# A change to a kernel

A Trainium2 kernel in raw Bass. Each change is traced through the code before it is run; then its result is given, and at the end why.

## The inputs

The reference program's inputs, by name, type and shape:

~~~text
x: float32 [12500, 64]
src: int32 [400000]
dst: int32 [400000]
edge_attr_64: float32 [400000, 64]
edge_type_8: int32 [400000]
node_type_4: int32 [12500]
L0_gnn_W1: float32 [128, 64]
L0_gnn_b1: float32 [64]
L0_gnn_W2: float32 [64, 64]
L0_gnn_b2: float32 [64]
L1_gnn_u: float32 [128, 64]
L1_gnn_W1: float32 [192, 64]
L1_gnn_b1: float32 [64]
L1_gnn_W2: float32 [64, 64]
L1_gnn_b2: float32 [64]
L2_gnn_W_gc: float32 [64, 3]
L2_gnn_b_gc: float32 [1, 3]
L2_gnn_W_lin: float32 [64, 64]
L2_gnn_b_lin: float32 [64]
L3_gnn_Wk: float32 [4, 64, 64]
L3_gnn_Wq: float32 [4, 64, 64]
L3_gnn_Wv: float32 [4, 64, 64]
L3_gnn_Wa: float32 [4, 64, 64]
L3_gnn_rel_att: float32 [4, 8, 16, 16]
L3_gnn_rel_msg: float32 [4, 8, 16, 16]
L3_gnn_rel_pri: float32 [4, 8]
~~~

## The kernel

This version passes the check below. Parts that the changes do not touch are left out, as marked.

~~~python
from contextlib import ExitStack
import concourse.bass as bass
from concourse import mybir
P = 128
SUB = 5
KS = 5
COLS = SUB * KS
F = 64
NB = 7
H, HD, ET, NTY = 4, 16, 8, 4
HR = HD + 1
ROW3 = H * (HR + 1)
AGW = F + 1
KEY = F + 2
PER = 6
GRP, CHUNK = 5, 125
# ... lines 17 to 26 left out
AX = mybir.AxisListType.X
def spread(ap, n):
    return ap.unsqueeze(len(ap.shape)).broadcast_to([*ap.shape, n])
# ... lines 30 to 33 left out
class Link:
    def __init__(self, eng, sem, base):
        self.eng, self.sem, self.base, self.n = eng, sem, base, 0
    def __call__(self, ins):
        ins.then_inc(self.sem, 1)
        self.n += 1
        self.eng.wait_ge(self.sem, self.base + self.n)
def gnn_program(nc, x, src, dst, attr, etype, ntype, w, out):
# ... lines 42 to 47 left out
    NT = -(-N // P)
    NP = NT * P
    NBAT = NT // NB
# ... lines 51 to 64 left out
    tab_t = scratch("tab_t", (NP * ET, 2 * F))
# ... lines 66 to 70 left out
    with ExitStack() as ctx, ExitStack() as ctx_a, ExitStack() as ctx_e, ExitStack() as ctx_b, ExitStack() as ctx_p, ExitStack() as ctx_0, ExitStack() as ctx_1, ExitStack() as ctx_2:
        def sb(name, shape, dt=F32, stack=ctx):
            return stack.enter_context(nc.sbuf_tensor(name, shape, dt))
        def sem(name):
            return ctx.enter_context(nc.semaphore(name))
        pair = [ctx.enter_context(nc.psum_tensor(f"pair{i}", [P, 1024], F32)) for i in range(2)]
        bank = [ctx.enter_context(nc.psum_tensor(f"bank{i}", [P, 512], F32)) for i in range(4)]
# ... lines 78 to 83 left out
        ident = sb("ident", [P, P])
# ... lines 85 to 111 left out
        b1_0 = sb("b1_0", [P, F])
        b2_0 = sb("b2_0", [P, F])
        w2_0 = sb("w2_0", [P, 2, F])
        w1_1 = sb("w1_1", [P, F])
        w1u_1 = sb("w1u_1", [F, F])
        u_col = sb("u_col", [F, 1])
# ... lines 118 to 124 stand in the diff
        w_a3 = sb("w_a3", [F, NTY, F])
        w_rel = sb("w_rel", [P, ET, F])
        pri = sb("pri", [F, H, ET])
        cnt = sb("cnt", [P, NT])
        lo_of = sb("lo_of", [P, NPAIR])
        pair_i = sb("pair_i", [1, 2, NPAIR], I32)
# ... lines 131 to 163 left out
        rat = sb("rat", [F, ET, F], F32, A)
# ... lines 165 to 189 left out
        sm = sb("sm", [P, 8, NB])
# ... lines 191 to 206 left out
        ya = [sb(f"ya{i}", [P, NB, F]) for i in range(3)]
        yb = [sb(f"yb{i}", [P, NB, F]) for i in range(3)]
        sq = sb("sq", [P, NB, F])
        cT = sb("cT", [P, NB, P])
# ... lines 211 to 221 left out
        xmT = [sb(f"xmT{i}", [P, NTY // 2, P], F32, N2) for i in range(2)]
        kvT = [sb(f"kvT{i}", [P, P], F32, N2) for i in range(2)]
        trow = [sb(f"trow{i}", [P, ET, 2 * F], F32, N2) for i in range(2)]
        N2.close()
        sel = sb("sel", [P, NB, NTY, F])
        src_in = sem("sources_in")
        ids_in, w_in, x_in, oob_in = sem("ids_in"), sem("w_in"), sem("x_in"), sem("joins_in")
        pre, prep_m, wprep2, prep_x = sem("pre"), sem("prep_m"), sem("wprep2"), sem("parts_done")
        cst_c = sem("cst_c")
        cst_p, cst_v, zeroed, prep, wprep = sem("cst_p"), sem("cst_v"), sem("zeroed"), sem("prep"), sem("wprep")
        e0_z = sem("starts_zeroed")
        l_st, l_tr, l_ev, l_mm, l_a, l_b, l_ao = [sem("l_" + n) for n in
                                                 ("staged", "tr", "ev", "mm", "a", "b", "a_out")]
        l_out = [sem(f"l_b_out{i}") for i in range(2)]
        a_st, a_col, a_cnt, a_sum, a_base, a_init, a_oh, a_od, a_pos, a_prod, a_adv, a_red, a_idx, a_hist, a_pre, a_done = [
            sem("a_" + n) for n in ("staged", "key_column", "counted", "totals", "base", "start", "onehot", "onehot_dst",
                                    "ranks", "prod", "advance", "hist_step", "index", "hist", "prefix", "indices")]
        a_tab, a_end, a_ctm = sem("a_pair_tables"), sem("a_ends"), sem("a_count_sums")
        a_ld = [sem(f"a_ld{i}") for i in range(2)]
        a_sc = [sem(f"a_scat{i}") for i in range(2)]
        p_ld = [sem(f"p_block{i}") for i in range(PER)]
        p_oh, p_mm, p_ac, p_zero = [sem("p_" + n) for n in ("onehot", "sums", "added", "zeroed")]
        fr, fr_w, scat = sem("first_rows_in"), sem("first_rows_out"), sem("starts_scattered")
        b_p1, b_a, b_s, b_u, b_tr, b_h, b_msg, b_st = [
            sem("b_" + n) for n in ("open", "side", "run", "sum", "tr", "relu", "msg", "staged")]
        c_t1, c_s, c_st = sem("c_keep"), sem("c_run"), sem("c_staged")
        d_q, d_pr, d_ar, d_mp, d_m, d_dm, d_ex, d_wm, d_ta, d_acc, d_st = [
            sem("d_" + n) for n in ("side", "prod", "score", "open", "max", "diff", "exp", "wmsg",
                                    "decay", "acc", "staged")]
        g_in = [sem(f"gat_in{i}") for i in range(KS)]
        e_in = [sem(f"side_in{i}") for i in range(2)]
        r_out = [sem(f"run_out{i}") for i in range(2)]
        k_tl, k_tr, k_ev, k_fu, k_tb, k_row, k_in, k_fix, k_sc = [
            sem("k_" + n) for n in ("tails", "tr", "ev", "full", "trback", "rows", "heads_in", "heads_out", "scan")]
        prv = sem("before_in")
        n_r = [sem(f"n_rows{b}") for b in range(NBAT)]
# ... lines 258 to 272 stand in the diff
        def sides(n, t, tp):
            return 16 * n * tiles_of(tp) + t * 8 + (16 if tp == 0 else 8)
        def gathered(eng, n, t, k):
            eng.wait_ge(g_in[k], (n * T + t) * (16 * SUB) + 16 * SUB)
        def scattered(eng, t, tp):
# ... lines 278 to 295 left out
        def with_products(eng, body, products):
# ... lines 297 to 299 left out
            for first, last, more in ((2, NBAT - 1, True), (NBAT, T - 2, False)):
                with loop(eng, first, last, 2) as t:
# ... lines 302 to 314 left out
        late = [(rat[h * HD:(h + 1) * HD, :, h * HD:(h + 1) * HD], w["L3_rel_att_T"][h]) for h in range(H)]
        loads = late + [
            (w_ab[:, 0, :], W1[0:F, :]), (w_ab[:, 1, :], W1[F:2 * F, :]),
            (w2_0[0:F, 0, :], W2), (w2_0[F:P, 1, :], W2),
            (b1_0[:], wide(w["L0_gnn_b1"])), (b2_0[:], wide(w["L0_gnn_b2"])),
# ... lines 320 to 326 stand in the diff
            for i, n in enumerate(("k", "v", "q")):
                loads.append((w_kvq[ty % 2 * F:ty % 2 * F + F, ty // 2, i * F:(i + 1) * F], w[f"L3_gnn_W{n}"][ty]))
            loads.append((w_a3[:, ty, :], w["L3_gnn_Wa"][ty]))
        for h in range(H):
            loads.append((w_rel[F + h * HD:F + (h + 1) * HD, :, h * HD:(h + 1) * HD],
# ... lines 332 to 337 left out
        def _(sp):
# ... lines 339 to 342 left out
            sp.wait_ge(zeroed, ZR)
# ... lines 344 to 438 left out
                             ).then_inc(n_out[c], 16)
            with loop(sp, 0, NBAT) as b:
                table_out("1", b, tab_x2)
            edge_io("c", None, c_s, run2, F, False)
            t_rows = tab_t.rearrange("(t p e) f -> p t (e f)", p=P, e=ET)
# ... lines 444 to 450 stand in the diff
                        b = b0 + j // NB
                        sp.wait_ge(tq, b + 1)
                        sp.dma_start(node_tiles(tab_q)[:, bass.ds(b * NB, NB), :], side[:, bass.ds(b * NB, NB), :]
                                     ).then_inc(n_out["2"], 16)
            sp.wait_ge(scat, 2 * 16 * NT)
# ... lines 456 to 465 left out
        def _(pool):
            pool.memset(ident[:], 0.0).then_inc(cst_p, 1)
# ... lines 468 to 472 left out
            pool.affine_select(out=ident[:], in_=ident[:], compare_op=ALU.not_equal, fill=1.0, base=0,
# ... lines 474 to 488 left out
            def scatter(t, tp, first):
                pool.wait_ge(a_ld[tp], t * (8 * SUB) + (16 * SUB if tp == 0 else 8 * SUB))
                pool.wait_ge(a_col, t + 1)
                pool.nop(nofuse=True)
                for k in range(KS):
                    pool.wait_ge(a_idx, t * KS + (k + 1))
                    pool.nop(nofuse=True)
# ... lines 496 to 520 left out
            def gathers(c, table, width, staged, per, used):
                def body(t, tp, first):
                    pool.wait_ge(staged, (t + 1) * per)
                    pool.nop(nofuse=True)
                    for k in range(KS):
# ... lines 526 to 529 left out
                        if not first:
                            pool.wait_ge(used, t * KS + (k - 1 if c == "c" else k - KS + 1))
                            pool.nop(nofuse=True)
# ... lines 533 to 558 left out
            for b in range(NBAT):
                pool.wait_ge(tq, b + 1)
# ... lines 561 to 563 left out
            for i in range(2):
                pool.wait_ge(t_o[i], 16 + 8 * NT)
# ... lines 566 to 568 left out
        def _(act):
            act.wait_ge(zeroed, ZR)
            def stage_x(b):
                act.activation(xst[:], x_sb[:, bass.ds(b * NB, NB), :], ACT.Copy).then_inc(l_st, 1)
            def products(b, i):
                act.wait_ge(l_tr, b + 1)
                stage_x(b + 1)
                act.activation(xTs[i][:, 0:4, :], pair[0][0:F, 0:512].rearrange("p (c n) -> p c n", c=4),
                               ACT.Copy).then_inc(l_ev, 1)
                act.activation(xTs[i][:, 4:NB, :], pair[0][0:F, 512:512 + (NB - 4) * P]
                               .rearrange("p (c n) -> p c n", n=P), ACT.Copy).then_inc(l_ev, 1)
                act.wait_ge(l_mm, b + 1)
                act.wait_ge(l_out[i], b * 8 + (16 if i == 0 else 8))
                act.activation(bst[i][:], pair[1][:, 0:NB * P].rearrange("p (c n) -> p c n", n=P)[:, :, F:2 * F],
                               ACT.Copy).then_inc(l_b, 1)
            def stage_a(t, tp):
                cs = bass.ds(t * KS, KS)
                act.activation(st_sh[tp][:], s_hb[:, :, cs], ACT.Copy).then_inc(a_st, 1)
                act.activation(st_dh[tp][:], d_hi[:, :, cs], ACT.Copy).then_inc(a_st, 1)
                act.activation(st_dl[tp][:], d_lo[:, :, cs], ACT.Copy).then_inc(a_st, 1)
            def key_column(t, tp):
                act.activation(at[tp][:, :, :, AGW], src_i[:, :, bass.ds(t * KS, KS)], ACT.Copy).then_inc(a_col, 1)
# ... lines 591 to 606 left out
            def stage(c, st, index, t, tp, with_pen):
                cs = bass.ds(t * KS, KS)
                act.activation(gi[tp][:], index[:, :, cs], ACT.Copy).then_inc(st, 1)
                if not with_pen:
                    act.activation(ct[tp][:], cont[:, :, cs], ACT.Copy).then_inc(st, 1)
                else:
                    act.activation(pn[tp][:], cont[:, :, cs], ACT.Copy, bias=-FAR, scale=FAR).then_inc(st, 1)
            act.wait_ge(a_done, 1)
            stage("b", b_st, src_i, 0, 0, True)
            def phase_b(t, tp, first):
                for k in range(KS):
# ... lines 618 to 622 left out
                    act.activation(hT[q][:, 0:2, :], bank[q][:, 0:256].rearrange("p (c n) -> p c n", c=2),
                                   ACT.Relu).then_inc(b_h, 1)
                    act.activation(hT[q][0:F, 2, :], bank[q][0:F, 256:384], ACT.Relu).then_inc(b_h, 1)
# ... lines 626 to 630 left out
            def root(c, n, lane):
                act.wait_ge(n_s[c], n + 1)
                act.activation(sm[:, lane + 2, :], sm[:, lane + 1, :], ACT.Sqrt, bias=eps_c[:, 0:1], scale=1.0 / F
                               ).then_inc(n_rt[c], 1)
            def node_columns(c, m):
                for i, n, source in ((0, 4, 0), (4, NB - 4, 512)):
                    act.activation(cT[0:m, i:i + n, :], pair[0][0:m, source:source + n * P].rearrange(
                        "p (c n) -> p c n", c=n), ACT.Copy).then_inc(n_ev[c], 1)
            def hidden1(b):
                act.wait_ge(n_m["1"], hidden_made(b))
                for i, n, source in ((0, 4, 0), (4, NB - 4, 512)):
                    act.activation(hTn[0:F, i:i + n, :], pair[1][0:F, source:source + n * P].rearrange(
                        "p (c n) -> p c n", c=n), ACT.Relu, bias=c_1[:, 0:1]).then_inc(n_ev["1"], 1)
            def columns1(b):
                act.wait_ge(n_m["1"], columns_made(b))
                node_columns("1", P)
            def update1(b):
                act.wait_ge(n_m["1"], update_made(b))
                if b >= 3:
                    act.wait_ge(n_use["1"], b - 2)
                act.activation(yb[b % 3][:], bank[0][:, 0:NB * F].rearrange("p (c f) -> p c f", c=NB), ACT.Relu
                               ).then_inc(n_ev["1"], 1)
# ... lines 653 to 666 left out
            act.wait_ge(n_use["1"], NBAT)
            stage("c", c_st, src_i, 0, 0, False)
            def phase_c(t, tp, first):
                if not first:
                    act.wait_ge(c_s, t * KS)
                stage("c", c_st, src_i, t + 1, 1 - tp, False)
# ... lines 673 to 694 stand in the diff
            evac_xm(0)
            evac_kv(0)
            for n in range(NT):
# ... lines 698 to 709 stand in the diff
                for k in range(KS):
                    n = t * KS + k
                    q = (tp + k) % 2
                    act.wait_ge(d_dm, n * 2 + 2)
                    if not (first and k < 2):
# ... lines 715 to 726 left out
            def columns3(b):
                act.wait_ge(n_m["3"], b * 2 + 1)
                for i, n in ((0, 4), (4, NB - 4)):
                    act.activation(cT[0:F, i:i + n, :], bank[i // 4][0:F, 0:n * P].rearrange("p (c n) -> p c n", c=n),
                                   ACT.Copy).then_inc(n_ev["3"], 1)
# ... lines 732 to 737 left out
        def _(pe):
            def transposes(dst_pair, source, m):
                pe.nop(nofuse=True)
                for i in range(NB):
                    last = pe.transpose(dst_pair[0:m, i * P:(i + 1) * P], source[:, i, 0:m], ident[:])
                return last
            pe.wait_ge(cst_v, 3)
            pe.wait_ge(pre, 5)
            def weights():
                pe.wait_ge(wprep, 2)
                for e in range(ET):
                    last = pe.matmul(bank[0][0:F, e * F:(e + 1) * F], rat[:, e, :], rat[:, e, :], start=True, stop=True)
                last.then_inc(prep_m, 1)
                pe.matmul(bank[1][0:F, 0:1], w1u_1[:], u_col[:], start=True, stop=True).then_inc(prep_m, 1)
                pe.wait_ge(wprep, 3)
                for o in range(0, NC, 512):
                    n = min(512, NC - o)
                    last = pe.matmul(pair[0][:, o:o + n], ones[0:1, :], joins[0:1, 0, o:o + n], start=True, stop=True)
                last.then_inc(prep_m, 1)
                pe.wait_ge(wprep, 5)
            def x_products(b, i):
                pe.wait_ge(l_ev, b * 2 + 2)
                pe.wait_ge(l_a, b + 1)
                for c in range(NB):
                    last = pe.matmul(pair[1][:, c * P:(c + 1) * P], xTs[i][:, c, :],
                                     w_ab[:].rearrange("p a f -> p (a f)"), start=True, stop=True)
                last.then_inc(l_mm, 1)
            def products(b, i):
# ... lines 766 to 768 left out
                transposes(pair[0], xst, F).then_inc(l_tr, 1)
                x_products(b, i)
            hist = bank[2][:, 0:NT]
            pe.matmul(hist, zero_bf[:], zero_bf[:, 0:NT], start=True, stop=False, skip_group_check=True)
            acc = bank[3][:, 0:SUB * NT]
            flat = lambda v: v.rearrange("p s h -> p (s h)")
            for s in range(SUB):
                counts = bank[1][0:GRP * HIS, s * (GRP * LOS):(s + 1) * (GRP * LOS)]
                for c in range(CL // CHUNK):
                    n = s * (CL // CHUNK) + c
                    pe.wait_ge(a_cnt, 2 * n + 2)
                    for g in range(0, CHUNK, GRP):
                        last = pe.matmul(counts, of_hi[n % 2][:, g:g + GRP, :].rearrange("p c h -> p (c h)"),
                                         of_lo[n % 2][:, g:g + GRP, :].rearrange("p c h -> p (c h)"),
                                         start=c == 0 and g == 0, stop=c == CL // CHUNK - 1 and g == CHUNK - GRP)
                    last.then_inc(a_ctm, 1)
            pe.wait_ge(a_cnt, 2 * SUB * (CL // CHUNK) + 1)
            pe.matmul(bank[0][:, 0:SUB * NT].rearrange("p (s h) -> p s h", s=SUB), ones[0:GRP * HIS, :],
# ... lines 787 to 790 left out
            def phase_a(t, tp, first):
                for k in range(KS):
# ... lines 793 to 797 left out
                    for s in range(SUB):
                        last = pe.matmul(hist, oh_lo[q][:, s, :], oh_hi[q][:, s, :], start=False, stop=False,
                                         skip_group_check=True)
                    last.then_inc(a_red, 1)
# ... lines 802 to 808 left out
            pe.matmul(bank[0][:, 0:NT], upper[:], deg[:], start=True, stop=True)
            pe.matmul(bank[1][:, 0:NT], ones[:], deg[:], start=True, stop=True).then_inc(a_hist, 1)
            pe.wait_ge(a_end, 1)
            pe.transpose(bank[2][0:NT, 0:P], ends[:, 3, :], ident[:]).then_inc(a_hist, 1)
            pe.wait_ge(a_end, 2)
            for o in range(0, NPAIR, 512):
                n = min(512, NPAIR - o)
                last = pe.matmul(pair[0][:, o:o + n], ones[0:NT, :], past[:, o:o + n], start=True, stop=True)
            last.then_inc(a_hist, 1)
            pe.wait_ge(a_done, 1)
            def rows_T(t, tp, k, early):
# ... lines 820 to 824 left out
                pe.nop(nofuse=True)
                for i in range(2):
                    pe.transpose(bank[q][:, i * P:(i + 1) * P],
                                 ub[q][:, 2 * i:2 * i + 2, :].rearrange("p s f -> p (s f)"), ident[:])
                pe.transpose(bank[q][0:F, 2 * P:3 * P], ub[q][:, 4, :], ident[:]).then_inc(b_tr, 1)
            def messages(t, tp, k, early):
# ... lines 831 to 835 left out
                o = bank[2 + q]
# ... lines 837 to 841 left out
            def bucket_sums(j, i, early):
# ... lines 843 to 845 left out
                for s in range(SUB):
                    last = pe.matmul(pair[i % 2][:, 0:AGW], ohb[i % 2][:, s, :], blk[i][:, s, 0:AGW],
                                     start=(s == 0), stop=(s == SUB - 1))
                last.then_inc(p_mm, 1)
# ... lines 850 to 860 left out
            def carry(n, width, parts):
                pe.wait_ge(k_tl, n + 1)
                for j in range(parts):
                    for s in range(SUB):
                        last = pe.transpose(pair[j][0:width, s * P:(s + 1) * P], tails[:, s, j, 0:width], ident[:])
                last.then_inc(k_tr, 1)
                pe.wait_ge(k_fu, n + 1)
                for j in range(parts):
                    into = carT[0:width, j, 0:NC].rearrange("w (p s) -> w s p", s=SUB)
                    for s in range(SUB):
                        last = pe.transpose(bank[j][:, s * width:(s + 1) * width], into[:, s, :],
                                            ident[0:width, 0:width])
                last.then_inc(k_tb, 1)
            carry(0, F, 1)
            def columns1(b):
                pe.wait_ge(n_v["1"], b + 1)
                transposes(pair[0], comb[b % 3], 2 * F).then_inc(n_m["1"], 1)
            columns1(0)
            for b in range(NBAT):
                pe.wait_ge(n_ev["1"], columns_done(b))
                for i, n in ((0, 4), (4, NB - 4)):
                    last = pe.matmul(pair[1][0:F, i * P:(i + n) * P], w1_1[:],
                                     cT[:, i:i + n, :].rearrange("p c n -> p (c n)"), start=True, stop=True)
                last.then_inc(n_m["1"], 1)
                if b + 1 < NBAT:
                    columns1(b + 1)
                pe.wait_ge(n_ev["1"], hidden_done(b))
                for i in range(NB):
                    last = pe.matmul(bank[0][:, i * F:(i + 1) * F], hTn[:, i, :], w2_1[:], start=True, stop=True)
                last.then_inc(n_m["1"], 1)
            carry(1, F, 1)
# ... lines 892 to 914 stand in the diff
                pe.wait_ge(ta1, n + 1)
# ... lines 916 to 936 stand in the diff
                products2(b)
            xm_T(0)
            project(0)
            for n in range(NT):
                b, j = n // NB, n % NB
                if n + 1 < NT:
                    xm_T(n + 1)
                typed_rows(n)
# ... lines 945 to 953 stand in the diff
                pe.wait_ge(n_v["3"], b + 1)
                pe.nop(nofuse=True)
                for i in range(NB):
                    last = pe.transpose(bank[i // 4][0:F, i % 4 * P:(i % 4 + 1) * P], ya[b % 3][:, i, :], ident[:])
                last.then_inc(n_m["3"], 1)
                pe.wait_ge(n_ev["3"], b * 2 + 2)
                if b:
                    pe.wait_ge(tv, NBAT + b)
                for i in range(NB):
                    o = pair[1][:, i * 256:(i + 1) * 256] if i < 4 else pair[0][:, (i - 4) * 256:(i - 3) * 256]
                    last = pe.matmul(o, cT[0:F, i, :], w_a3[:].rearrange("p a f -> p (a f)"),
                                     start=True, stop=True)
                last.then_inc(n_m["3"], 1)
        @block.vector
        def _(v):
            TT = v.tensor_tensor
            TS = v.tensor_scalar
            tokens = iter(range(20))
            def token():
                i = next(tokens)
                return v.memset(marks[:, i:i + 1], 0.0)
            v.memset(zeros[:], 0.0).then_inc(zeroed, 1)
# ... lines 976 to 981 stand in the diff
            v.memset(cont[:, :, 0:1], 0.0).then_inc(zeroed, 1)
            v.memset(nt_i[:], 0).then_inc(zeroed, 1)
# ... lines 984 to 990 stand in the diff
                v.memset(at[i][:, :, :, F:F + 1], 1.0).then_inc(pre, 1)
            v.memset(zero_bf[:], 0.0).then_inc(pre, 1)
            v.memset(eps_c[:], LN_EPS).then_inc(pre, 1)
            v.memset(nmask[:, :, NT:NT + 1], 0.0).then_inc(pre, 1)
            v.memset(before_i[:, 0:1], -1).then_inc(zeroed, 1)
# ... lines 996 to 998 left out
            v.tensor_copy(idn_bf[:], ident[:]).then_inc(cst_v, 1)
# ... lines 1000 to 1002 left out
            link(TS(lo_bf[:], upper[:], -1.0, 1.0, ALU.mult, ALU.add))
            v.wait_ge(zeroed, ZR)
            v.wait_ge(src_in, 16)
            def part(parts, ids_, *ops):
                link(TS(part_i[:], ids_[:, :, 0:CL], *ops))
# ... lines 1008 to 1013 left out
            for s in range(SUB):
                for c in range(CL // CHUNK):
# ... lines 1016 to 1018 left out
                    TT(of_hi[n % 2][:], spread_mid(iota_bf[:, 0:HIS], CHUNK), spread(d_hi[:, s, cols_], HIS), ALU.is_equal
                       ).then_inc(a_cnt, 1)
                    TT(of_lo[n % 2][:], spread_mid(iota_bf[:, 0:LOS], CHUNK), spread(d_lo[:, s, cols_], LOS), ALU.is_equal
# ... lines 1022 to 1024 left out
            for s in range(SUB):
                link(TT(joint[:, s], bank[1][0:GRP * HIS, s * (GRP * LOS):(s + 1) * (GRP * LOS)]
                        .rearrange("p (c l) -> p c l", c=GRP), spread(own_c[:], LOS), ALU.mult))
            link(v.tensor_reduce(by_lo[:], joint[:].rearrange("p s c l -> p s l c"), AX, ALU.add))
            for s in range(SUB):
                link(TT(by_h[:, s].rearrange("p (h l) -> p h l", h=HIS), spread_mid(by_lo[:, s], HIS), spread(own_h[:], LOS),
                        ALU.mult))
            token().then_inc(a_cnt, 1)
# ... lines 1033 to 1035 left out
            link(v.tensor_copy(cntp[:], bank[0][:, 0:SUB * NT].rearrange("p (s h) -> p s h", s=SUB)))
            link(v.tensor_reduce(ends[:, 0, :], cntp[:].rearrange("p s h -> p h s"), AX, ALU.add))
            v.tensor_tensor_scan(ends[:, 1, :], ones[:, 0:NT], ends[:, 0, :], 0.0, ALU.mult, ALU.add).then_inc(ch_pre, 1)
# ... lines 1039 to 1043 left out
            token().then_inc(a_base, 1)
            link(TS(part_i[:], dst_i[:], 127, None, ALU.bitwise_and))
            v.tensor_copy(d_lo[:, :, 0:CL], part_i[:]).then_inc(prep, 1)
            def heads_of_chains():
# ... lines 1048 to 1050 left out
                link(TT(same[:], dst_i[:], spread(first_i[:], CL), ALU.is_equal))
                link(v.tensor_reduce(head_n[:], same[:], AX, ALU.add))
# ... lines 1053 to 1056 left out
                link(TS(apart[:], apart[:], SKIP, None, ALU.mult))
                link(TT(joined_x[:], head_x[:], apart[:], ALU.add))
                link(v.scalar_tensor_tensor(t_idx[:, :, 0:CL], src_i[:, :, 0:CL], float(ET), t_idx[:, :, 0:CL],
                                            ALU.mult, ALU.add))
            def weights():
# ... lines 1062 to 1066 left out
                link(TS(pri[:], pri[:], 1.0 / float(HD) ** 0.5, None, ALU.mult))
                v.wait_ge(x_in, 64)
                for ty in range(NTY):
                    TS(nmask[:, ty, 0:NT], nt_i[:], float(ty), None, ALU.is_equal).then_inc(wprep2, 1)
                token().then_inc(wprep, 2)
# ... lines 1072 to 1074 left out
                link(TT(joins[0:1, 0, :], joins[0:1, 0, :], joins[0:1, 1, :], ALU.mult))
                token().then_inc(wprep, 1)
                v.wait_ge(prep_m, 3)
                TT(w_rel[0:F, :, 0:F].rearrange("p e (h d) -> p e h d", h=H),
                   bank[0][0:F, :].rearrange("p (e h d) -> p e h d", e=ET, h=H),
                   spread(pri[:].rearrange("p h e -> p e h"), HD), ALU.mult).then_inc(wprep, 1)
                TT(c_1[:], bank[1][0:F, 0:1], b1_1[:], ALU.add).then_inc(wprep2, 1)
                link(v.tensor_copy(fj[:], pair[0][:, 0:NC]))
                TS(fjp[:], fj[:], 1.0, FAR, ALU.subtract, ALU.mult).then_inc(wprep, 1)
            def side_rows(b, i):
# ... lines 1085 to 1087 left out
                TT(side[:, bass.ds(b * NB, NB), :],
                   pair[1][:, 0:NB * P].rearrange("p (c n) -> p c n", n=P)[:, :, 0:F],
# ... lines 1090 to 1104 left out
            def positions(t, tp, k, first):
# ... lines 1106 to 1113 left out
                with nc.allow_low_precision(reason="one whole number of each row is not zero"):
                    v.tensor_reduce(ag_idx[tp][:, k, :], prod[q][:], AX, ALU.add).then_inc(a_idx, 1)
# ... lines 1116 to 1126 left out
            v.tensor_copy(deg[:], bank[2][:, 0:NT]).then_inc(a_pre, 1)
# ... lines 1128 to 1130 left out
            v.tensor_tensor_scan(W(1), ones[:, 0:NT], W(0), 0.0, ALU.mult, ALU.add).then_inc(ch_pre, 1)
# ... lines 1132 to 1152 left out
            TS(past[:], jj[0:NT, :], endT[:, 0:1], None, ALU.is_gt).then_inc(a_end, 1)
# ... lines 1154 to 1157 left out
            TS(pair_i[0:1, 1, :], pair[0][0:1, 0:NPAIR], float(NT - 1), None, ALU.min).then_inc(a_tab, 1)
# ... lines 1159 to 1168 left out
            token().then_inc(a_done, 1)
            def cols(a, b):
                return a[:, b * NB:(b + 1) * NB]
            def x_rows(b):
                return x_sb[:, b * NB:(b + 1) * NB, :]
# ... lines 1174 to 1183 left out
            def open_max(t, tp, k, first):
                TT(p1[:], previous(tp, k, F, first), spread(pn[tp][:, :, k], F), ALU.add).then_inc(b_p1, 1)
# ... lines 1186 to 1197 left out
            def open_bucket(t, i, first):
# ... lines 1199 to 1202 left out
                v.scalar_tensor_tensor(ohb[i % 2][:], spread_mid(iota_bf[:], SUB), lo_of[:, bass.ds(j, 1)],
                                       spread(blk[i][:, :, AGW], P), ALU.add, ALU.is_equal).then_inc(p_oh, 1)
            def add_bucket(j, i, first):
# ... lines 1206 to 1210 left out
                TT(cnt[:, bass.ds(tile, 1)], cnt[:, bass.ds(tile, 1)], pair[i % 2][:, F:AGW], ALU.add).then_inc(p_ac, 1)
# ... lines 1212 to 1247 left out
            def carry(n, width, parts, run_done):
# ... lines 1249 to 1251 left out
                else:
# ... lines 1253 to 1255 left out
                    v.tensor_copy(o[:, :, 1], spread(r[:, :, :, HR], HR)).then_inc(k_tl, 1)
                v.wait_ge(k_tr, n + 1)
                for j in range(parts):
                    klink(v.tensor_copy(tailT[0:width, j, :].rearrange("w (p s) -> w s p", s=SUB),
                                       pair[j][0:width, 0:NC].rearrange("w (s p) -> w s p", s=SUB)))
# ... lines 1261 to 1267 left out
                elif n == 1:
                    v.tensor_tensor_scan(upto(0), J0, tT(0), 0.0, ALU.mult, ALU.add).then_inc(k_fu, 1)
                else:
# ... lines 1271 to 1276 left out
                    klink(TT(tT(0), tT(0), fT(1), ALU.mult))
                    v.tensor_tensor_scan(upto(0), fT(0), tT(0), 0.0, ALU.mult, ALU.add).then_inc(k_fu, 1)
                v.wait_ge(k_tb, n + 1)
                v.wait_ge(k_in, 16 * SUB * (n + 1))
                if parts == 1:
                    TT(heads[:, :, 0:width], heads[:, :, 0:width],
                       bank[0][:, 0:SUB * width].rearrange("p (s f) -> p s f", s=SUB), ALU.max if n == 0 else ALU.add
                       ).then_inc(k_row, 1)
                else:
                    o = heads[:].rearrange("p s (h d) -> p s h d", h=H)
                    i0, i1 = [bank[j][:, 0:SUB * width].rearrange("p (s h d) -> p s h d", s=SUB, h=H) for j in (0, 1)]
# ... lines 1288 to 1292 left out
                    klink(TT(o[:, :, :, 0:HR], o[:, :, :, 0:HR], spread(hw[:, 1], HR), ALU.mult))
                    klink(TT(kept, i0, spread(hw[:, 2], HR), ALU.mult))
                    TT(o[:, :, :, 0:HR], o[:, :, :, 0:HR], kept, ALU.add).then_inc(k_row, 1)
            def norm(c, link, y, lane, roots, dst):
                mean, var, std, scale = [sm[:, lane + i, :] for i in range(4)]
                link(v.tensor_reduce(mean, y, AX, ALU.add))
                link(TS(mean, mean, -1.0 / F, None, ALU.mult))
                link(TT(y, y, spread(mean, F), ALU.add))
                link(TT(sq[:], y, y, ALU.mult))
                v.tensor_reduce(var, sq[:], AX, ALU.add).then_inc(n_s[c], 1)
                v.wait_ge(n_rt[c], roots)
                link(v.reciprocal(scale, std))
                return TT(dst, y, spread(scale, F), ALU.mult)
# ... lines 1306 to 1315 left out
            link1, link2, link3 = [Link(v, ch_n[c], 0) for c in "123"]
            roots = {c: 0 for c in "123"}
            def root_of(c):
                roots[c] += 1
                return roots[c]
            def gather1(b):
                y, both = ya[b % 3][:], comb[b % 3]
                r = rows_in(b, 0)
                link1(TT(y, r[:, :, 0:F], spread(cols(dmask, b), F), ALU.mult))
                link1(TT(y, y, x_rows(b), ALU.add))
                if b >= 3:
                    v.wait_ge(n_m["1"], columns_made(b - 3))
                link1(norm("1", link1, y, 0, root_of("1"), both[:, :, 0:F]))
                TT(both[:, :, F:2 * F], side[:, b * NB:(b + 1) * NB, :], spread(cols(cnt, b), F), ALU.mult
                   ).then_inc(n_v["1"], 1)
            def update1(b):
                y = yb[b % 3][:]
                v.wait_ge(n_ev["1"], update_done(b))
                link1(TT(y, y, comb[b % 3][:, :, 0:F], ALU.add))
                norm("1", link1, y, 4, root_of("1"), x_rows(b)).then_inc(n_use["1"], 1)
                v.wait_ge(n_use["1"], b + 1)
            klink(TS(cnt[:], cnt[:], 1.0, None, ALU.max))
            klink(v.reciprocal(cnt[:], cnt[:]))
# ... lines 1339 to 1343 left out
            def phase_c(t, tp, first):
                v.wait_ge(c_st, t * 2 + 2)
                v.wait_ge(r_out[tp], sides(1, t, tp))
                for k in range(KS):
# ... lines 1348 to 1350 left out
                    TT(p1[:], previous(tp, k, F, first), spread(ct[tp][:, :, k], F), ALU.mult).then_inc(c_t1, 1)
                    v.wait_ge(c_t1, n + 1)
                    gathered(v, 1, t, k)
                    TT(run_view(tp, F)[:, :, k, :], p1[:], gat[:, k, :, 0:F], ALU.add).then_inc(c_s, 1)
            each_iteration(v, phase_c)
            def gather2(b):
                r = rows_in(b, 1)
# ... lines 1358 to 1365 stand in the diff
                link2(TT(g, o[:, :, F:F + 3], spread_mid(bgc[:], NB), ALU.add))
                link2(TS(g, g, 0.0, None, ALU.max))
# ... lines 1368 to 1377 stand in the diff
                TT(xm[b % 2][:], x_rows(b).unsqueeze(2).broadcast_to([P, NB, NTY, F]),
# ... lines 1379 to 1399 stand in the diff
            def before3(tp, k, first):
                if k:
                    return rows3(tp)[:, :, k - 1]
                return zrow if first else rows3(1 - tp)[:, :, KS - 1]
            def weigh(t, tp, k):
                n, q = t * KS + k, (tp + k) % 2
                v.wait_ge(d_ex, n * 2 + 2)
                TT(wm[q][:, :, :, 0:HD], gat[:, k, :, F:2 * F].rearrange("p s (h d) -> p s h d", h=H),
                   spread(wm[q][:, :, :, HD], HD), ALU.mult).then_inc(d_wm, 1)
            def decay(t, tp, k, first):
# ... lines 1410 to 1412 left out
                TT(ta[:], before3(tp, k, first)[:, :, :, 0:HR], spread(al[q][:], HR), ALU.mult).then_inc(d_ta, 1)
# ... lines 1414 to 1418 left out
            def phase_d(t, tp, first):
# ... lines 1420 to 1422 left out
                for k in range(KS):
# ... lines 1424 to 1428 left out
                    v.nop(nofuse=True)
# ... lines 1430 to 1432 left out
                    TT(pr[:], gat[:, k, :, 0:F], cur[:], ALU.mult).then_inc(d_pr, 1)
# ... lines 1434 to 1439 left out
                    v.tensor_reduce(ar[:], pr[:].rearrange("p s (h d) -> p s h d", h=H), AX, ALU.add
# ... lines 1441 to 1443 left out
                    TT(mp[:], before3(tp, k, first)[:, :, :, HR], spread(pn[tp][:, :, k], H), ALU.add
# ... lines 1445 to 1458 left out
            def gather3(b):
                a = rows_in(b, 2).rearrange("p c (h d) -> p c h d", h=H)
                inv = s4[:, b % 3]
                if b >= 3:
                    v.wait_ge(n_v["3"], b - 2)
                    v.wait_ge(n_m["3"], (b - 3) * 2 + 1)
                link3(v.reciprocal(inv, a[:, :, :, HD]))
                link3(TT(inv, inv, spread(cols(dmask, b), H), ALU.mult))
                TT(ya[b % 3][:].rearrange("p c (h d) -> p c h d", h=H), a[:, :, :, 0:HD], spread(inv, HD), ALU.mult
                   ).then_inc(n_v["3"], 1)
            def update3(b):
                z = yb[b % 3][:]
                v.wait_ge(n_m["3"], b * 2 + 2)
                for c0, n, o in ((0, 4, pair[1]), (4, NB - 4, pair[0])):
                    ins = TT(sel[:, c0:c0 + n], o[:, 0:n * 256].rearrange("p (c a f) -> p c a f", c=n, a=NTY),
                             nmask[:, :, b * NB + c0:b * NB + c0 + n].rearrange("p y t -> p t y").unsqueeze(3)
                             .broadcast_to([P, n, NTY, F]), ALU.mult)
                    if c0 == 0:
                        link3(ins)
                    else:
                        ins.then_inc(tv, 1)
                v.wait_ge(tv, NBAT + b + 1)
                link3(TT(sel[:, :, 0:2], sel[:, :, 0:2], sel[:, :, 2:4], ALU.add))
                link3(TT(z, sel[:, :, 0], x_rows(b), ALU.add))
                link3(TT(z, z, sel[:, :, 1], ALU.add))
                norm("3", link3, z, 4, root_of("3"), x_rows(b)).then_inc(n_use["3"], 1)
# ... lines 1485 to 1488 left out
_WEIGHTS = ["L0_gnn_W1", "L0_gnn_b1", "L0_gnn_W2", "L0_gnn_b2", "L1_gnn_u", "L1_gnn_W1", "L1_gnn_b1",
            "L1_gnn_W2", "L1_gnn_b2", "L2_gnn_W_gc", "L2_gnn_b_gc", "L2_gnn_b_lin", "L3_gnn_Wk", "L3_gnn_Wq",
            "L3_gnn_Wv", "L3_gnn_Wa", "L3_gnn_rel_msg", "L3_gnn_rel_pri"]
def kernel(**inputs):
# ... lines 1493 to 1498 left out
    laid["L2_W_lin_T"] = _np.ascontiguousarray(_np.asarray(inputs["L2_gnn_W_lin"]).T)
# ... lines 1500 to 1509 left out
~~~

## The check

Each version is built for the chip and then run in the instruction-level simulator with its race detector on. The run must end, and the outputs must be finite and agree with the reference within bounds. A version can fail by a data race, a semaphore race, a deadlock, NaN or inf, wrong values, a read of memory that it has not written, or a refusal by the build. The simulator fills memory that was never written with NaN and refuses most reads of bytes that still belong to an earlier tile. The race detector takes semaphore waits and drains, with what follows from them, as order. Queue order serves between TensorE's matmuls and transposes, except in the row-tile case below; on another engine it does not order a compute instruction's write after an earlier compute instruction's read, whatever the distance. It also counts as data races, when nothing orders them, two engines on one PSUM bank and 32-partition quadrant, reads included; two matmuls from different row tiles of one tiling mode into one bank and quadrant; and two Pool instructions in which different Q7 cores both read or both write the same 16 partitions, the cores being counted from each operand's start partition. A wait on an engine's compute instruction covers its earlier compute instructions. Most reads of SBUF or PSUM bytes last written under another tensor's name are refused, padding included.

## Change 1, to the kernel above

~~~diff
--- before.py
+++ after.py
@@ -118,7 +118,7 @@
         b1_1 = sb("b1_1", [F, 1])
         c_1 = sb("c_1", [F, 1])
         w2_1 = sb("w2_1", [F + 1, F])
-        w_2 = sb("w_2", [F, F + 3])
+        w_2 = sb("w_2", [P, 2, F + 3])
         bgc = sb("bgc", [P, 3])
         blin = sb("blin", [P, F])
         w_kvq = sb("w_kvq", [P, NTY // 2, 3 * F])
@@ -258,15 +258,16 @@
         n_use, n_v, n_s, n_rt, n_m, n_ev = [{c: sem(f"n{c}_{n}") for c in "123"} for n in
                                             ("used", "dve", "squares", "root", "pe", "act")]
         n_out = {c: sem(f"n{c}_out") for c in "12"}
-        tp1, tp2, tp4, tq = sem("t_xT"), sem("t_proj"), sem("t_prod"), sem("t_queries")
-        ta1, ta2, ta3, tv = sem("t_xT_sb"), sem("t_kvT_sb"), sem("t_rows"), sem("t_masked")
+        tp1, tp2, tp3, tp4, tq = sem("t_xT"), sem("t_proj"), sem("t_query_mm"), sem("t_prod"), sem("t_queries")
+        ta1, ta2, ta3, tv = sem("t_xT_sb"), sem("t_kvT_sb"), sem("t_key_rows"), sem("t_masked")
+        tv3 = sem("t_value_rows")
         t_o = [sem(f"t_out{i}") for i in range(2)]
         ch_pre, ch_k = sem("ch_pre"), sem("ch_k")
         ch_n = {c: sem(f"ch_n{c}") for c in "123"}
         o_out = sem("out_written")
         def run_view(tp, width):
             return run_sb[tp][:, :, 0:KS * width].rearrange("p s (k f) -> p s k f", f=width)
-        ZR = 10
+        ZR = 11
         SPREAD = [[0], [1], [2, 3], [4], [5]]
         def tiles_of(tp):
             return (T + 1 - tp) // 2
@@ -320,7 +321,8 @@
             (w1_1[:], w["L1_gnn_W1"][0:2 * F, :]), (w1u_1[:], w["L1_gnn_W1"][2 * F:3 * F, :]),
             (u_col[:], col(w["L1_gnn_u"][0])), (b1_1[:], col(w["L1_gnn_b1"])),
             (w2_1[0:F, :], w["L1_gnn_W2"]), (w2_1[F:F + 1, :], w["L1_gnn_b2"].rearrange("(a n) -> a n", a=1)),
-            (w_2[:, 0:F], w["L2_W_lin_T"]), (w_2[:, F:F + 3], w["L2_gnn_W_gc"]),
+            (w_2[0:F, 0, 0:F], w["L2_W_lin_T"]), (w_2[0:F, 0, F:F + 3], w["L2_gnn_W_gc"]),
+            (w_2[F:P, 1, 0:F], w["L2_W_lin_T"]), (w_2[F:P, 1, F:F + 3], w["L2_gnn_W_gc"]),
             (bgc[:], wide(w["L2_gnn_b_gc"][0])), (blin[:], wide(w["L2_gnn_b_lin"])),
         ]
         for ty in range(NTY):
@@ -444,7 +446,8 @@
             with loop(sp, 0, NBAT - 1, 2) as b0:
                 for j in range(2 * NB):
                     n = b0 * NB + j
-                    sp.wait_ge(ta3, n * 2 + 4)
+                    sp.wait_ge(ta3, n + 1)
+                    sp.wait_ge(tv3, n + 1)
                     sp.dma_start(t_rows[:, bass.ds(n, 1), :], trow[j % 2][:].rearrange("p e f -> p (e f)").unsqueeze(1)
                                  ).then_inc(t_o[j % 2], 16)
                     if j % NB == NB - 1:
@@ -673,22 +676,22 @@
             each_iteration(act, phase_c)
             def columns2(b):
                 act.wait_ge(n_m["2"], b * 2 + 1)
-                node_columns("2", F)
+                act.activation(cT[:, 0:NB // 2, :], bank[2][:, 0:NB // 2 * P].rearrange("p (c n) -> p c n", n=P),
+                               ACT.Copy).then_inc(n_ev["2"], 1)
+                act.activation(cT[0:F, NB // 2, :], bank[2][0:F, NB // 2 * P:(NB // 2 + 1) * P], ACT.Copy
+                               ).then_inc(n_ev["2"], 1)
             def evac_xm(n):
                 act.wait_ge(tp1, n + 1)
-                act.activation(xmT[n % 2][:], bank[0][:, n % 2 * 256:n % 2 * 256 + 256].rearrange("p (a n) -> p a n", a=2),
+                act.activation(xmT[n % 2][:], bank[0][:, 0:2 * P].rearrange("p (a n) -> p a n", a=2),
                                ACT.Copy).then_inc(ta1, 1)
             def evac_kv(n):
                 act.wait_ge(tp2, n + 1)
                 act.activation(kvT[n % 2][:], bank[1][:, n % 2 * P:n % 2 * P + P], ACT.Copy).then_inc(ta2, 1)
-            def evac_rows(n):
-                for hb in range(2):
-                    act.wait_ge(tp4, n * 2 + (hb + 1))
-                    if hb == 0:
-                        act.wait_ge(t_o[n % 2], 16 * (n // 2) + 16)
-                    act.activation(trow[n % 2][:, :, hb * F:(hb + 1) * F],
-                                   pair[1][:, 512 * hb:512 * hb + 512].rearrange("p (e f) -> p e f", e=ET),
-                                   ACT.Copy).then_inc(ta3, 1)
+            def key_rows(n):
+                act.wait_ge(tp4, n * 2 + 1)
+                act.wait_ge(t_o[n % 2], 16 * (n // 2) + 16)
+                act.activation(trow[n % 2][:, :, 0:F], pair[1 - n % 2][:, 0:512].rearrange("p (e f) -> p e f", e=ET),
+                               ACT.Copy).then_inc(ta3, 1)
             columns2(0)
             root("2", 0, 4)
             columns2(1)
@@ -698,12 +701,11 @@
                 b, j = n // NB, n % NB
                 if n + 1 < NT:
                     evac_xm(n + 1)
-                evac_rows(n)
-                if n + 1 < NT:
                     evac_kv(n + 1)
-                if j == 1 and b + 1 < NBAT:
+                if j == 3 and b + 1 < NBAT:
                     root("2", b + 1, 4)
-                if j == 2 and b + 2 < NBAT:
+                key_rows(n)
+                if j == 4 and b + 2 < NBAT:
                     columns2(b + 2)
             stage("d", d_st, t_idx, 0, 0, True)
             def phase_d(t, tp, first):
@@ -892,23 +894,27 @@
             def columns2(b):
                 pe.wait_ge(n_v["2"], b + 1)
                 if b:
-                    pe.wait_ge(n_ev["2"], 2 * b)
-                transposes(pair[0], ya[b % 3], F).then_inc(n_m["2"], 1)
+                    pe.wait_ge(n_s["2"], b)
+                pe.nop(nofuse=True)
+                for i in range(NB // 2):
+                    pe.transpose(bank[2][:, i * P:(i + 1) * P],
+                                 ya[b % 3][:, 2 * i:2 * i + 2, :].rearrange("p c f -> p (c f)"), ident[:])
+                pe.transpose(bank[2][0:F, NB // 2 * P:(NB // 2 + 1) * P], ya[b % 3][:, NB - 1, :], ident[:]
+                             ).then_inc(n_m["2"], 1)
             def products2(b):
                 pe.wait_ge(n_ev["2"], 2 * b + 2)
-                if b:
-                    pe.wait_ge(n_s["2"], b)
-                for i in range(NB):
-                    last = pe.matmul(bank[2][:, i * (F + 3):(i + 1) * (F + 3)], cT[0:F, i, :], w_2[:],
-                                     start=True, stop=True)
-                last.then_inc(n_m["2"], 1)
+                for i in range(NB // 2):
+                    pe.matmul(bank[2][:, 2 * i * (F + 3):2 * (i + 1) * (F + 3)], cT[:, i, :],
+                              w_2[:].rearrange("p a f -> p (a f)"), start=True, stop=True)
+                pe.matmul(bank[2][:, (NB - 1) * (F + 3):NB * (F + 3)], cT[0:F, NB // 2, :], w_2[0:F, 0, :],
+                          start=True, stop=True).then_inc(n_m["2"], 1)
             def xm_T(n):
                 pe.wait_ge(tv, n // NB + 1)
-                if n >= 2:
-                    pe.wait_ge(ta1, n - 1)
+                if n:
+                    pe.wait_ge(ta1, n)
                 pe.nop(nofuse=True)
                 for a in range(2):
-                    last = pe.transpose(bank[0][:, (2 * (n % 2) + a) * P:(2 * (n % 2) + a + 1) * P],
+                    last = pe.transpose(bank[0][:, a * P:(a + 1) * P],
                                         xm[n // NB % 2][:, n % NB, 2 * a:2 * a + 2, :].rearrange("p a f -> p (a f)"), ident[:])
                 last.then_inc(tp1, 1)
             def project(n):
@@ -916,21 +922,24 @@
                 if n >= 2:
                     pe.wait_ge(ta2, n - 1)
                 for a in range(2):
-                    pe.matmul(bank[1][:, n % 2 * P:n % 2 * P + P], w_kvq[:, a, 0:2 * F], xmT[n % 2][:, a, :],
-                              start=(a == 0), stop=(a == 1))
+                    last = pe.matmul(bank[1][:, n % 2 * P:n % 2 * P + P], w_kvq[:, a, 0:2 * F], xmT[n % 2][:, a, :],
+                                     start=(a == 0), stop=(a == 1))
+                last.then_inc(tp2, 1)
                 if n % NB == 0 and n:
                     pe.wait_ge(tq, n // NB)
                 for a in range(2):
                     last = pe.matmul(bank[3][:, n % NB * F:n % NB * F + F], xmT[n % 2][:, a, :],
                                      w_kvq[:, a, 2 * F:3 * F], start=(a == 0), stop=(a == 1))
-                last.then_inc(tp2, 1)
+                last.then_inc(tp3, 1)
             def typed_rows(n):
                 pe.wait_ge(ta2, n + 1)
-                pe.wait_ge(ta3, n * 2 + 2)
+                if n >= 2:
+                    pe.wait_ge(ta3, n - 1)
+                    pe.wait_ge(tv3, n - 1)
                 pe.nop(nofuse=True)
                 for g in range(2):
                     rows_ = slice(g * F, (g + 1) * F)
-                    pe.matmul(pair[1][:, g * 512:(g + 1) * 512], kvT[n % 2][rows_, :],
+                    pe.matmul(pair[1 - n % 2][:, g * 512:(g + 1) * 512], kvT[n % 2][rows_, :],
                               w_rel[rows_].rearrange("p e f -> p (e f)"), start=True, stop=True).then_inc(tp4, 1)
             for b in range(2):
                 columns2(b)
@@ -945,9 +954,9 @@
                 if n + 1 < NT:
                     project(n + 1)
                 if b + 2 < NBAT:
-                    if j == 1:
+                    if j == 4:
                         columns2(b + 2)
-                    if j == 4:
+                    if j == 6:
                         products2(b + 2)
             carry(2, H * HR, 2)
             for b in range(NBAT):
@@ -976,6 +985,7 @@
             v.memset(x_sb[:, NT - 1:NT + NB, :], 0.0).then_inc(zeroed, 1)
             v.memset(w_rel[:], 0.0).then_inc(zeroed, 1)
             v.memset(w2_0[:], 0.0).then_inc(zeroed, 1)
+            v.memset(w_2[:], 0.0).then_inc(zeroed, 1)
             v.memset(src_i[:, :, CL:CL + KS], 0).then_inc(zeroed, 1)
             v.memset(t_idx[:, :, CL:CL + KS], 0).then_inc(zeroed, 1)
             v.memset(cont[:, :, CL:CL + KS], 0.0).then_inc(zeroed, 1)
@@ -984,7 +994,6 @@
             for sems in (r_out, t_o, l_out):
                 for q in sems:
                     token().then_inc(q, 16)
-            token().then_inc(ta3, 2)
             token().then_inc(l_a, 1)
             v.memset(ones[:], 1.0).then_inc(cst_v, 1)
             for i in range(2):
@@ -1358,8 +1367,7 @@
                 if b >= 3:
                     v.wait_ge(n_m["2"], (b - 3) * 2 + 1)
                 TT(ya[b % 3][:], r[:, :, 0:F], spread(cols(dr, b), F), ALU.mult).then_inc(n_v["2"], 1)
-            def update2(b):
-                z = yb[b % 3][:]
+            def gates2(b):
                 o = bank[2][:, 0:NB * (F + 3)].rearrange("p (c f) -> p c f", c=NB)
                 g = sq[:, :, 0:3]
                 v.wait_ge(n_m["2"], b * 2 + 2)
@@ -1368,10 +1376,23 @@
                 link2(v.tensor_reduce(sm[:, 0, :], g, AX, ALU.max))
                 link2(TT(g, g, spread(sm[:, 0, :], 3), ALU.is_equal))
                 link2(v.tensor_reduce(sm[:, 1, :], g, AX, ALU.add))
+            def centre2(b):
+                z = yb[b % 3][:]
+                o = bank[2][:, 0:NB * (F + 3)].rearrange("p (c f) -> p c f", c=NB)
+                mean = sm[:, 4, :]
                 link2(TT(z, o[:, :, 0:F], spread(sm[:, 1, :], F), ALU.mult))
                 link2(TT(z, z, x_rows(b), ALU.add))
-                link2(norm("2", link2, z, 4, root_of("2"), x_rows(b)))
-                typed(b)
+                link2(v.tensor_reduce(mean, z, AX, ALU.add))
+                link2(TS(mean, mean, -1.0 / F, None, ALU.mult))
+                link2(TT(z, z, spread(mean, F), ALU.add))
+            def squares2(b):
+                z = yb[b % 3][:]
+                link2(TT(sq[:], z, z, ALU.mult))
+                v.tensor_reduce(sm[:, 5, :], sq[:], AX, ALU.add).then_inc(n_s["2"], 1)
+            def scale2(b):
+                v.wait_ge(n_rt["2"], b + 1)
+                link2(v.reciprocal(sm[:, 7, :], sm[:, 6, :]))
+                link2(TT(x_rows(b), yb[b % 3][:], spread(sm[:, 7, :], F), ALU.mult))
             def typed(b):
                 if b >= 2:
                     v.wait_ge(tp1, NB * (b - 1))
@@ -1379,21 +1400,43 @@
                    nmask[:, :, b * NB:(b + 1) * NB].rearrange("p y t -> p t y").unsqueeze(3).broadcast_to([P, NB, NTY, F]),
                    ALU.mult).then_inc(tv, 1)
             def queries(b):
-                v.wait_ge(tp2, NB * (b + 1))
+                v.wait_ge(tp3, NB * (b + 1))
                 v.tensor_copy(side[:, b * NB:(b + 1) * NB, :], bank[3][:, 0:NB * F].rearrange("p (c f) -> p c f", c=NB)
                               ).then_inc(tq, 1)
+            def value_rows(n):
+                v.wait_ge(tp4, n * 2 + 2)
+                v.wait_ge(t_o[n % 2], 16 * (n // 2) + 16)
+                v.tensor_copy(trow[n % 2][:, :, F:2 * F], pair[1 - n % 2][:, 512:1024].rearrange("p (e f) -> p e f", e=ET)
+                              ).then_inc(tv3, 1)
             carry(1, F, 1, c_s)
             gather2(0)
             gather2(1)
-            update2(0)
+            gates2(0)
+            centre2(0)
+            squares2(0)
+            scale2(0)
+            typed(0)
             for b in range(NBAT):
-                if b:
-                    queries(b - 1)
+                n0 = b * NB
+                value_rows(n0)
                 if b + 2 < NBAT:
                     gather2(b + 2)
                 if b + 1 < NBAT:
-                    update2(b + 1)
-            queries(NBAT - 1)
+                    gates2(b + 1)
+                value_rows(n0 + 1)
+                if b + 1 < NBAT:
+                    centre2(b + 1)
+                value_rows(n0 + 2)
+                if b + 1 < NBAT:
+                    squares2(b + 1)
+                value_rows(n0 + 3)
+                if b + 1 < NBAT:
+                    scale2(b + 1)
+                    typed(b + 1)
+                value_rows(n0 + 4)
+                value_rows(n0 + 5)
+                queries(b)
+                value_rows(n0 + 6)
             def rows3(tp):
                 return run_sb[tp][:].rearrange("p s (k h d) -> p s k h d", k=KS, h=H)
             zrow = zst[:].rearrange("p s (h d) -> p s h d", h=H)
~~~

### Trace

1. Hunks in order.
- `w_2` grows to `[P, 2, F + 3]`.
- Semaphores `tp3` and `tv3` are added, and `ZR` goes from 10 to 11.
- The loads of `w_2` become four.
- SP waits on `ta3` and `tv3`, n+1 each.
- ACT: `columns2` reads bank[2], `evac_xm` uses columns 0:256 of bank[0], and `key_rows` replaces `evac_rows` in a new order.
- PE: `columns2`/`products2` are paired in bank[2], `xm_T` is single-slot, `project` signals `tp2` then `tp3`, and `typed_rows` alternates `pair[1 - n % 2]`. The calls move to j=4 and j=6.
- DVE: memset of `w_2`, the `ta3` token removed, `update2` split in four, `value_rows` added, loop interleaved.

2. Are the widened weights fully written and correct? `v.memset(w_2[:], 0.0).then_inc(zeroed, 1)` adds the eleventh increment, matching `ZR = 11`, and `sp.wait_ge(zeroed, ZR)` precedes SP's loads of `w_2`. The loads fill rows 0:64 of slot 0 and rows 64:128 of slot 1; the other blocks stay zero. The four destinations are disjoint. The threshold on `w_in` is left out; `loads` is a list, and nothing printed shows a fixed count that the two extra entries break. Growth is 536 − 268 = 268 bytes per partition.

3. Shapes of the paired path. `ya[:, 2i:2i+2, :]` is [128,128], so its transpose puts tile 2i on rows 0:64 and tile 2i+1 on 64:128. Three such blocks fill columns 0:384; the seventh tile fills 0:64 × 384:512, exactly one bank. ACT copies `cT[:, 0:3, :]` and `cT[0:F, 3, :]`, both written before they are read. Each product has 134 columns: 0:134, 134:268, 268:402, then 402:469. Tile c lands at 67c, as the view in `gates2` expects. The last product contracts over rows 0:64 after full-height ones; that is a different tiling mode, into disjoint columns, with no accumulation across them. Shapes close.

4. Can bank[2] be touched by two engines at once? Transposes(b) give `n_m`=2b+1; ACT waits for it and gives `n_ev`=2b+2; `products2` waits for that and gives `n_m`=2b+2; `gates2` waits for that. The next transposes wait `n_s["2"]` ≥ b, raised by `squares2(b-1)` after the linked reads in `centre2`. For b=2, PE waits `n_s` ≥ 2, after `centre2(1)`. For `cT`, ACT's wait for 2b+1 also covers `products2(b-1)`. Closed.

5. Startup order. PE columns2(0) and products2(0); DVE gates, centre, squares give `n_s`=1; ACT root(0) gives `n_rt`=1; `scale2(0)` and `typed(0)` give `tv`=1. ACT's columns2(1) follows its root(0), while PE columns2(1) needs only `n_v` ≥ 2 and `n_s` ≥ 1. No cycle; `products2(1)` gets `n_ev`=4. PE then enters `xm_T(0)`.

6. Is one slot in bank[0] enough? `xm_T(n)` waits `ta1` ≥ n, the evacuation of n−1, so the rewrite and the ACT read never overlap. `xmT[(n+1)%2]` was last read by project(n−1), issued before xm_T(n+1), whose `tp1` ACT waits for. This also covers the query matmuls, although `tp2` now fires earlier.

7. Does `project(n+1)` write bank[1] while ACT reads the other half? `typed_rows(n)` comes before it and has `pe.wait_ge(ta2, n + 1)`, so evac_kv(n) is finished. `kvT[(n+1)%2]` was last read by typed_rows(n−1), ahead of project(n+1) on PE, and ACT waits for `tp2` n+2. Closed. In bank[3], project(7) waits `tq` ≥ 1 after its key/value group; queries(0) needs `tp3` ≥ 7, given by project(6) in trip 5. queries(0) does not wait for project(7).

8. The alternating pair. n=0 uses pair[1], n=1 pair[0], n=2 pair[1] with `ta3` ≥ 1 and `tv3` ≥ 1, meaning both readers of n=0 are done. For n=20 both must be ≥ 19, covering tile 18. The halves g=0 and g=1 are separate 512-fp32 banks, so the row tiles at 0 and 64 never share a bank, and ACT reads one while DVE reads the other. First uses: layer 1's ACT reads ended before PE passed `hidden_done`/`columns_done`, and carry(1)'s DVE read of pair[0] precedes `k_fu`, which PE waits for. The Trainium skill states that any two engines on one bank and quadrant collide, reads included, so the g split matters; the separate banks close it.

9. `trow`: ACT writes columns 0:F, DVE columns F:2F. Both wait `t_o[n % 2]` ≥ 16(n//2)+16: n=0 gets the token's 16, n=2 needs 32, the first DMA. SP waits n+1 on both semaphores, so both halves are in place; the full DMA count reaches each writer. With the `ta3` token gone, `ta3` counts only ACT's one per tile. DVE's first write follows `tp4`=2, which follows ACT's evac_kv(0) and PE's earlier work, so older users of those bytes on both engines are covered.

10. Deadlock over a middle batch b, n0=7b. ACT at j=3 has done evac_kv(n0+4), needing project(n0+4), which follows typed_rows(n0+3) with `tv3` ≥ n0+2; DVE reached that before `centre2`. Root(b+1) then needs `squares2(b+1)`, placed after value_rows(n0+2), whose `t_o` wait needs the DMA of tile n0: key and value rows n0, both earlier. DVE's value_rows(n0+3) needs only PE and the DMA of n0+1. `scale2` needs the root, whose ACT instruction is now free. At j=4 PE needs `n_v` ≥ b+3 and `n_s` ≥ b+2, both already given; ACT's columns2(b+2) follows key_rows(n0+4), and PE consumes it at j=6. xm_T(n0+7) needs `tv` ≥ b+2 from typed(b+1), before value_rows(n0+4). No loop.

11. The last batch: the guards drop gather, gates, root and columns; at n=NT−1 ACT runs only key_rows. Tiles n0..n0+6 are each drained once by DVE, and queries(b) once. SP's `tq` wait at j=6 comes after its DMA and needs only queries(b), already before value_rows(n0+6).

12. DVE hazards after the split: gates2 writes lanes 0 and 1 through `link2`; centre2 reads lane 1. `squares2`'s unlinked reduce is ordered by ACT's `n_s` wait and then `n_rt` ≥ b+1, before lane 5 or `sq` is written again. ACT writes lane 6 again only after `n_s`, which covers the linked reciprocal. `typed(b+1)` waits `tp1` ≥ 7b, covering readers of xm[(b+1)%2]. Closed.

13. Carry(2) rewrites both pairs. It waits `k_tl`, which comes on DVE after phase d; phase d's inputs come from ACT's stage "d", issued after the last key_rows. ACT and DVE reads are therefore both finished.

14. No fault found. The riskiest new access is typed_rows on the alternating pair with two draining engines; `pe.wait_ge(ta3, n - 1)` and `pe.wait_ge(tv3, n - 1)` close it. Residual risk lies in left-out lines: the `w_in` threshold and the total space. The forecast is a pass.

Verdict before the run: it passes the check (chance of passing: 85 in 100).

### Result

The version passed the check. It also gave the right result on a Trainium2 chip.

## Why change 1 passed

A near version failed with a data race:

~~~text
PsumBankConflict: PSUM bank conflict (core 0): Activation READ(bank0) and the earlier PE WRITE(bank0) both use PSUM bank 4, partitions 0-31, and nothing orders them: the earlier instruction is PE instruction #12984 and engine Activation is only synchronized with PE instructions through #12980.
Prior Instruction I-7676 :  PE Matmult out=[dt.float32@bank0_set+128:[[512, 128], [1, 128]]] in=[dt.float32@ident_set:[[128, 128], [1, 128]], dt.float32@xm0_set+384:[[1792, 128], [1, 128]]] start_tensor_calc=True stop_tensor_calc=True is_transpose=True tile_size=(128, 128) tile_position=(0, 0)  update:S[t_xT]++1
[cut]
~~~

From that version to this one (the hunks that bear on the fault; 4 others are left out):

~~~diff
--- before.py
+++ after.py
@@ -687,5 +687,5 @@
             def evac_kv(n):
                 act.wait_ge(tp2, n + 1)
-                act.activation(kvT[n % 2][:], bank[0][:, (2 + n % 2) * P:(3 + n % 2) * P], ACT.Copy).then_inc(ta2, 1)
+                act.activation(kvT[n % 2][:], bank[1][:, n % 2 * P:n % 2 * P + P], ACT.Copy).then_inc(ta2, 1)
             def key_rows(n):
                 act.wait_ge(tp4, n * 2 + 1)
@@ -925,5 +923,5 @@
                     pe.wait_ge(ta2, n - 1)
                 for a in range(2):
-                    last = pe.matmul(bank[0][:, (2 + n % 2) * P:(3 + n % 2) * P], w_kvq[:, a, 0:2 * F], xmT[n % 2][:, a, :],
+                    last = pe.matmul(bank[1][:, n % 2 * P:n % 2 * P + P], w_kvq[:, a, 0:2 * F], xmT[n % 2][:, a, :],
                                      start=(a == 0), stop=(a == 1))
                 last.then_inc(tp2, 1)
~~~

The easiest place to break was the PE write of `xm_T(n+1)` beside ACT's `evac_kv(n)`. `xm_T` waits only for `ta1` (and `tv`), so nothing orders it after that read.

What keeps it right is that the key/value product goes to `bank[1][:, n % 2 * P:n % 2 * P + P]` and `evac_kv` reads it there, while `xm_T` uses `bank[0][:, a * P:(a + 1) * P]`. In bank[1], `typed_rows(n)` has `pe.wait_ge(ta2, n + 1)` ahead of `project(n + 1)`. In bank[0], `pe.wait_ge(ta1, n)` orders the rewrite after `evac_xm(n-1)`.

The near version put both in bank[0]: columns 0:256 for the transposes, and `bank[0][:, (2 + n % 2) * P:(3 + n % 2) * P]` for the product. The message names the PE write: `bank0_set+128`, from `xm0_set+384` (tile 1 of its batch, a=1), updating `t_xT`. The ACT read is named only by bank. It is likely `evac_kv(0)`, released by `tp2` at #12980 while `xm_T(1)` ends at #12984.

The deciding rule is that two engines on one bank and quadrant need an order even at disjoint columns. The PSUM page states it, and the message applies it.

The trace in hindsight. Step 7 finds the `ta2` wait that separates `evac_kv(n)` from `project(n+1)` in bank[1]. Step 6 closes bank[0].

One slip, step 3: "Each product has 134 columns" is false for the last product, which has 67 (402:469), as the step's own range shows. The other counts hold on recount: 268 bytes of growth, `ta3` and `tv3` ≥ 19 at n=20, `t_o` 32 at n=2, `tv` ≥ b+2 for `xm_T(n0+7)`.

Step 13 rests on a left-out DVE call when it places `k_tl` after phase d. Steps 2 and 14 left open the `w_in` threshold and the total space. The pass settles these for the simulator and build; the correct chip result is separate evidence.

To carry over. When PSUM tiles are repacked, check every pair of engines that touch one bank and quadrant, disjoint columns included: a wait on one tile's evacuation does not order a later read of another tile in the same bank.
